# A change to a kernel

A Trainium2 kernel in raw Bass. Each change is traced through the code before it is run; then its result is given, and at the end why.

## The inputs

From the reference program:

~~~python
kernel_name = 'mk_seq_postln_d1_jaxref_r8_56b916'
_drawn_inputs = setup_inputs
def setup_inputs(seed: int=0):
    np.random.seed(seed)
    _w = jnp.asarray
    def _L0_attn_setup():
        import jax, jax.numpy as jnp
        import numpy as np
        D_MODEL = 256
        N_QUERY = 4
        N_HEAD = 8
        D_HEAD = D_MODEL // (N_QUERY * N_HEAD)
        D_KV = D_HEAD * N_HEAD
        BATCH, SEQ = (2, 256)
        key = jax.random.key(seed)
        ks = jax.random.split(key, 5)
        w_scale = 1.0 / np.sqrt(D_MODEL).astype(np.float32)
        x = jax.random.normal(ks[0], (BATCH, SEQ, D_MODEL), jnp.float32)
        Wq = jax.random.normal(ks[1], (D_MODEL, D_MODEL), jnp.float32) * w_scale
        Wk = jax.random.normal(ks[2], (D_KV, D_MODEL), jnp.float32) * w_scale
        Wv = jax.random.normal(ks[3], (D_KV, D_MODEL), jnp.float32) * w_scale
        memory = jax.random.normal(ks[4], (D_KV, D_KV), jnp.float32) * 0.02
        memory_norm = jnp.ones((D_KV, 1), jnp.float32)
        memory_weight = jnp.ones((1,), jnp.float32)
        return dict(x=x, Wq=Wq, Wk=Wk, Wv=Wv, memory=memory, memory_norm=memory_norm, memory_weight=memory_weight)
    _L0_attn_in = _L0_attn_setup()
    def _L0_ffn_setup():
        import jax, jax.numpy as jnp
        import numpy as np
        D_MODEL = 256
        D_EXPERT = 1024
        EPS = 1e-08
        def ternary_quant(w):
            scale = jnp.mean(jnp.abs(w)) + EPS
            q = jnp.clip(jnp.round(w / scale), -1.0, 1.0) * scale
            return w + jax.lax.stop_gradient(q - w)
        key = jax.random.key(seed)
        k_x, k_up, k_gate, k_down = jax.random.split(key, 4)
        std_in = 1.0 / np.sqrt(D_MODEL)
        std_exp = 1.0 / np.sqrt(D_EXPERT)
        return {'x': jax.random.normal(k_x, (4, 256, D_MODEL), dtype=jnp.float32), 'W_up': jax.random.normal(k_up, (D_EXPERT, D_MODEL), dtype=jnp.float32) * std_in, 'W_gate': jax.random.normal(k_gate, (D_EXPERT, D_MODEL), dtype=jnp.float32) * std_in, 'W_down': jax.random.normal(k_down, (D_MODEL, D_EXPERT), dtype=jnp.float32) * std_exp}
    _L0_ffn_in = _L0_ffn_setup()
    _d = {'L0_attn_x': _L0_attn_in['x'], 'L0_attn_Wq': _L0_attn_in['Wq'], 'L0_attn_Wk': _L0_attn_in['Wk'], 'L0_attn_Wv': _L0_attn_in['Wv'], 'L0_attn_memory': _L0_attn_in['memory'], 'L0_attn_memory_norm': _L0_attn_in['memory_norm'], 'L0_attn_memory_weight': _L0_attn_in['memory_weight'], 'L0_ffn_W_up': _L0_ffn_in['W_up'], 'L0_ffn_W_gate': _L0_ffn_in['W_gate'], 'L0_ffn_W_down': _L0_ffn_in['W_down']}
    _x0 = _d['L0_attn_x']
    _d['L0_attn_x'] = jax.random.normal(jax.random.fold_in(jax.random.key(seed), 1), (2, 1024, 256), dtype=_x0.dtype)
    del _x0
    return _d
def setup_inputs(seed=0):
    import zlib
    import numpy as np
    out = dict(_drawn_inputs(seed))
    spreads = {'L0_attn_memory_norm': (1.0, 0.2)}
    factors = {}
    for name, (base, spread) in spreads.items():
        noise = np.random.default_rng([zlib.crc32(name.encode()), seed]).standard_normal(out[name].shape)
        drawn = base * np.exp(spread * noise) if base else spread * noise
        out[name] = jnp.asarray(drawn.astype(out[name].dtype))
    for name, factor in factors.items():
        out[name] = (out[name] * factor).astype(out[name].dtype)
    return out
~~~

## The kernel

This version passes the check below. Parts that the changes do not touch are left out, as marked.

~~~python
from contextlib import ExitStack
import concourse.bass as bass
from concourse import mybir
F32 = mybir.dt.float32
BF16 = mybir.dt.bfloat16
FP16 = mybir.dt.float16
ALU = mybir.AluOpType
ACT = mybir.ActivationFunctionType
AX = mybir.AxisListType
P = 128
BATCH, SEQ, DM = 2, 1024, 256
NQ, NH, DH = 4, 8, 8
DKV = NH * DH
DE = 1024
SCALE = float(1.0 / (DH ** 0.5))
LN_EPS = 1e-5
Q_EPS = 1e-8
PIECES = 3
HALF = 512
CHUNKS = BATCH * SEQ // HALF
TPC = HALF // P
KC = DM // P
PROD_ROWS = PIECES * PIECES * DH
MAX_ROW = 96
ROWS = MAX_ROW + PIECES
TB = SEQ // P
HG = 4
ITERS = (SEQ // HALF) * NQ
QUADS = 4 * ITERS
TILES = TB * HG
PAIRS = HG * TPC
VW = 32
SELW = (HG - 1) * VW + VW // 2
PSLOTS = 16
JOBS = (2, 0, 1)
ER = DE // P
CONSTS = 7
FINE = 2.0 ** -11
HID = 2.0 ** -8
def attention_ffn_kernel(nc, x, Wq, Wk, Wv, memory, memory_norm, memory_weight, W_up, W_gate, W_down, out):
    with ExitStack() as ctx:
        def sb(name, shape, dt=F32):
            return ctx.enter_context(nc.sbuf_tensor(name, shape, dt))
        def sem(name):
            return ctx.enter_context(nc.semaphore(name))
# ... lines 46 to 48 left out
        kop = sb("kop", [P, BATCH, NH, SEQ], BF16)
# ... lines 50 to 53 left out
        identb = sb("identb", [P, P], BF16)
# ... lines 55 to 57 left out
        mpc = sb("mpc", [P, 2, P], BF16)
        mrow = sb("mrow", [PIECES * PAIRS, 2, P], BF16)
# ... lines 60 to 62 left out
        WT = sb("WT", [P, KC, 3 * P])
# ... lines 64 to 94 left out
        ps = ctx.enter_context(nc.psum_tensor("ps", [P, 8, HALF], F32))
        DOWN_BANKS = (6, 7)
        ACC, MISC_SLOT, SEL0 = 7, 20, 64
        MISC = 4 + MISC_SLOT % 3
        def nth(j):
            return JOBS.index(j) + 1
        def x_bank(ch, kc):
            return kc if ch < 2 else 4 + kc
        def proj_bank(ch, j):
            return ((2, 3, 4, 5), (6, 7, 4, 5), (6, 7, 5, 4), (6, 7, 5, 4))[ch][j]
        def mem_bank(ch, st):
            return st % 2 if ch == 0 else 4 + st % 2
        def slot_of(t):
            return t + (t >= MISC_SLOT)
        qd = nc.dram_tensor("q_pieces", (PIECES, BATCH, ITERS, DKV, HALF), BF16, kind="Internal").ap()
        kd = nc.dram_tensor("k_pieces", (PIECES, BATCH, DKV, SEQ), BF16, kind="Internal").ap()
        x_in = [sem(f"x_in{c}") for c in range(CHUNKS)]
        zero_rows = sem("zero_rows")
        memd_zero, w_in, mem_in, mw_in = sem("memd_zero"), sem("w_in"), sem("mem_in"), sem("mw_in")
        ident_ready, const_ready = sem("ident_ready"), sem("const_ready")
        vop_set = sem("vop_set")
        wt_ready, wt_copied = sem("wt_ready"), sem("wt_copied")
        xt_ready, xt_copied = sem("xt_ready"), sem("xt_copied")
        proj_ready, hi_done, v_done = sem("proj_ready"), sem("hi_done"), sem("v_done")
        rest_done, mid_done, lo_done = sem("rest_done"), sem("mid_done"), sem("lo_done")
        neg_done, exp_done, em_done, sig_done = sem("neg_done"), sem("exp_done"), sem("em_done"), sem("sig_done")
        pc_out = [sem(f"pc_out{j}") for j in range(3)]
        mem_ready, mem_scaled, xr_done = sem("mem_ready"), sem("mem_scaled"), sem("xr_done")
        w_step, rm_step = sem("w_step"), sem("rm_step")
        kop_in = [sem(f"kop_in{b}") for b in range(BATCH)]
        qop_in = [sem(f"qop_in{c}") for c in range(4)]
        mrow_in = [sem(f"mrow_in{c}") for c in range(4)]
        score_a, max_done = sem("score_a"), sem("max_done")
        split_step, mt_ready, mt_copied = sem("split_step"), sem("mt_ready"), sem("mt_copied")
        score_b, prob_done, pv_done = sem("score_b"), sem("prob_done"), sem("pv_done")
        acc_saved, sel_ready, rden_done, sel_used = sem("acc_saved"), sem("sel_ready"), sem("rden_done"), sem("sel_used")
        f_in, fsum_done, fsum_all, fscale_step = sem("f_in"), sem("fsum_done"), sem("fsum_all"), sem("fscale_step")
        f_in2, tern_step = sem("f_in2"), sem("tern_step")
        tt_ready, tt_copied, fine_done = sem("tt_ready"), sem("tt_copied"), sem("fine_done")
        y_done, stat_done, var_done, rstd_done = sem("y_done"), sem("stat_done"), sem("var_done"), sem("rstd_done")
        z_done, zt_ready, zhi_done, zrest_done, zp_done = sem("z_done"), sem("zt_ready"), sem("zhi_done"), sem("zrest_done"), sem("zp_done")
        up_ready, gate_ready, silu_done, hid_done = sem("up_ready"), sem("gate_ready"), sem("silu_done"), sem("hid_done")
        hhi_done, hrest_done, hlo_done = sem("hhi_done"), sem("hrest_done"), sem("hlo_done")
        down_ready, y2_done, yout_done = sem("down_ready"), sem("y2_done"), sem("yout_done")
        out_done = [sem(f"out_done{b}") for b in range(BATCH)]
        x_t = x.rearrange("b (t p) d -> p (b t) d", p=P)
        out_t = out.rearrange("b (t p) d -> p (b t) d", p=P)
        f_dram = [W_up.rearrange("(p r) d -> p (r d)", r=ER), W_gate.rearrange("(p r) d -> p (r d)", r=ER),
                  W_down.rearrange("(c p) e -> p c e", p=P)]
        def fraw_to(w):
            return fraw[:, :].rearrange("p (c e) -> p c e", c=KC) if w == 2 else fraw[:, :]
        def at(i, c, k):
            return i + (c + k) // 4, (c + k) % 4
        def is_last(i):
            return isinstance(i, int) and i == ITERS - 1
        def chunk(g):
            b, hs = g % 2, g // 2
            return b, hs, slice(TB * b + TPC * hs, TB * b + TPC * (hs + 1))
        def out_parts(g):
            return [slice(0, TPC)] if g + 1 < CHUNKS else [slice(0, 2), slice(2, TPC)]
        def zbank(g, kc):
            return (2 if g == 0 else 4) + kc
        def is_first(i, c):
            return isinstance(i, int) and 4 * i + c == 0
        def exists(i, c, k):
            return not isinstance(i, int) or 4 * i + c + k < QUADS
        def all_quads(eng, quad):
            for c in range(4):
                quad(0, c)
            with eng.Fori(1, ITERS - 1) as i:
                for c in range(4):
                    quad(i, c)
            for c in range(4):
                quad(ITERS - 1, c)
        block = ctx.enter_context(nc.Block())
        @block.sync
        def _(sp):
            sp.dma_start(wraw[:, 0:2, :], Wq.rearrange("(c p) d -> p c d", p=P)).then_inc(w_in, 16)
            sp.dma_start(wraw[0:DKV, 2, :], Wk).then_inc(w_in, 16)
            sp.dma_start(wraw[DKV:P, 2, :], Wv).then_inc(w_in, 16)
            for ch in range(CHUNKS):
                sp.dma_start(xr[:, TPC * ch:TPC * (ch + 1), :], x_t[:, TPC * ch:TPC * (ch + 1), :]).then_inc(x_in[ch], 16)
            sp.wait_ge(memd_zero, 1)
            for k in range(2):
                for src, cols in ((memory, slice(DKV * k, DKV * (k + 1))), (memory_norm, slice(P + k, P + k + 1))):
                    sp.dma_start(memd[DKV * k:DKV * (k + 1), cols], src.rearrange("(h d) m -> d h m", d=DH),
                                 allow_slow_non_contiguous=True).then_inc(mem_in, 16)
            sp.dma_start(w1[:, 0:1], memory_weight.rearrange("(o n) -> o n", o=1).broadcast_to([P, 1])).then_inc(mw_in, 16)
            def load_qop(i, c):
                b, hg = c // 2, c % 2
                for a in range(PIECES):
                    src = qd[a, b, i].rearrange("(d h) s -> d (h s)", d=DH)[:, HG * HALF * hg:HG * HALF * (hg + 1)]
                    rows = slice(DH * PIECES * a, DH * PIECES * (a + 1))
                    sp.dma_start(qop[rows, c, :, :].rearrange("r h s -> r (h s)"),
                                 src.unsqueeze(0).broadcast_to([PIECES, DH, HG * HALF])).then_inc(qop_in[c], 16)
            def load_kop(b):
                sp.wait_ge(pc_out[2], 32 * (b + 1))
                for a in range(PIECES):
                    rows = slice(DH * PIECES * a, DH * PIECES * (a + 1))
                    sp.dma_start(kop[rows, b, :, :].rearrange("r h t -> r (h t)"),
                                 kd[:, b].rearrange("k (d h) t -> k d (h t)", d=DH)).then_inc(kop_in[b], 16)
            for ch in range(CHUNKS):
                b, hs = ch // 2, ch % 2
                if ch == 0:
                    sp.wait_ge(zero_rows, 2)
                for j in JOBS:
                    sp.wait_ge(lo_done, 3 * ch + nth(j))
                    if j == 1 and hs == 1:
                        load_kop(b)
                    if j < 2:
                        dst = qd[:, b, hs * NQ + 2 * j:hs * NQ + 2 * j + 2].rearrange("a n f s -> (n f) a s")
                        sp.dma_start(dst, pcs[j][:, :, :]).then_inc(pc_out[j], 16)
                    else:
                        dst = kd[:, b, :, hs * HALF:(hs + 1) * HALF].rearrange("a f s -> f a s")
                        sp.dma_start(dst, pcs[2][0:DKV, :, :]).then_inc(pc_out[j], 16)
                if ch == 0:
                    sp.wait_ge(pc_out[0], 16)
                    load_qop(0, 0)
                if ch == 1:
                    load_qop(0, 1)
                if ch == 2:
                    sp.wait_ge(pc_out[0], 16 * 3)
                    load_qop(0, 2)
            for j in range(2):
                sp.wait_ge(pc_out[j], 16 * CHUNKS)
            def move_max(i, c):
                sp.wait_ge(mt_copied, 4 * i + c + 1)
                sp.dma_start(qop[MAX_ROW:ROWS, c, :, :].rearrange("a h s -> a (h s)"), mrow[:, c % 2, :]).then_inc(mrow_in[c], 16)
            def quad(i, c):
                if exists(i, c, 3):
                    if not is_first(i, c):
                        sp.wait_ge(score_b, TILES * (4 * i + c))
                    load_qop(*at(i, c, 3))
                if exists(i, c, 1):
                    move_max(*at(i, c, 1))
            move_max(0, 0)
            all_quads(sp, quad)
            for g in range(CHUNKS):
                b, _, tiles = chunk(g)
                for sts in out_parts(g):
                    sp.wait_ge(yout_done, TPC * g + sts.stop)
                    sp.dma_start(out_t[:, tiles, :][:, sts, :], yout[:, b, sts, :]).then_inc(out_done[b], 16)
            sp.wait_ge(out_done[0], 16 * 2)
            sp.wait_ge(out_done[1], 16 * 3)
        @block.gpsimd
        def _(pool):
# ... lines 241 to 245 left out
            pool.memset(memd[:, :], 0.0).then_inc(memd_zero, 1)
            pool.tensor_copy(identb[:, :], identf[:, :]).then_inc(const_ready, 1)
            pool.memset(ones[:, :], 1.0).then_inc(const_ready, 1)
            pool.memset(negexp[:, :], -0.5).then_inc(const_ready, 1)
            pool.memset(mpc[:, :, :], 0.0).then_inc(const_ready, 1)
            pool.memset(zeros[:, :], 0.0).then_inc(const_ready, 1)
            pool.memset(coarse[:, :], 1.0 / FINE).then_inc(const_ready, 1)
            pool.wait_ge(const_ready, CONSTS - 1)
            pool.memset(kop[MAX_ROW:ROWS, :, :, :], 1.0).then_inc(const_ready, 1)
            def set_vop(b):
                pool.memset(vop[:, b, :, :, DH:DH + 1], 1.0).then_inc(vop_set, 1)
                pool.memset(vop[:, b, :, :, DH + 1:VW], 0.0).then_inc(vop_set, 1)
            pool.wait_ge(const_ready, CONSTS)
            set_vop(0)
            def add_mem(ch):
                for st in range(TPC):
                    n = TPC * ch + st
                    pool.wait_ge(mem_scaled, n + 1)
                    pool.tensor_tensor(xr[:, n, :], xr[:, n, :], amem[:, n % 2, :], ALU.add).then_inc(xr_done, 1)
            def split_max(i, c):
                q = 4 * i + c
                if not (isinstance(i, int) and q < 2):
                    pool.wait_ge(mt_ready, q - 1)
                pool.wait_ge(max_done, PAIRS * (q + 1))
                m, pc = mx[:, c % 2, :], mpc[:, c % 2, :]
                pool.tensor_tensor(pc[:, 0:PAIRS], m, zeros[:, :], ALU.add).then_inc(split_step, 1)
                pool.wait_ge(split_step, 4 * q + 1)
                pool.tensor_tensor(mrest[:, :], m, pc[:, 0:PAIRS], ALU.subtract).then_inc(split_step, 1)
                pool.wait_ge(split_step, 4 * q + 2)
                pool.tensor_tensor(pc[:, PAIRS:2 * PAIRS], mrest[:, :], zeros[:, :], ALU.add).then_inc(split_step, 1)
                pool.wait_ge(split_step, 4 * q + 3)
                pool.tensor_tensor(pc[:, 2 * PAIRS:3 * PAIRS], mrest[:, :], pc[:, PAIRS:2 * PAIRS], ALU.subtract).then_inc(split_step, 1)
            for ch in range(CHUNKS):
                for j in JOBS:
                    np_ = P if j < 2 else DKV
                    pool.wait_ge(mid_done, 3 * ch + nth(j))
                    pool.tensor_tensor(pcs[j][0:np_, 2, :], rest[j][0:np_, :], pcs[j][0:np_, 1, :], ALU.subtract).then_inc(lo_done, 1)
                if ch == 1:
                    add_mem(0)
                    add_mem(1)
                if ch == 3:
                    split_max(0, 0)
                if ch > 1:
                    add_mem(ch)
            def ternary(w, part):
                if part == 0:
                    pool.wait_ge(f_in2, 16 * (w + 1))
                    pool.tensor_scalar(tneg[:, :], fraw[:, :], wscale[:, w, 2:3], None, ALU.is_lt).then_inc(tern_step, 1)
                    pool.tensor_scalar(tern[:, w, :], fraw[:, :], wscale[:, w, 1:2], None, ALU.is_gt).then_inc(tern_step, 1)
                else:
                    pool.wait_ge(tern_step, 3 * w + 2)
                    pool.tensor_tensor(tern[:, w, :], tern[:, w, :], tneg[:, :], ALU.subtract).then_inc(tern_step, 1)
                    pool.wait_ge(tern_step, 3 * w + 3)
            def quad(i, c):
                if exists(i, c, 1):
                    split_max(*at(i, c, 1))
                if isinstance(i, int) and i == 0:
                    if c == 0:
                        pool.wait_ge(fscale_step, 3)
                    ternary(c // 2, c % 2)
                if is_last(i) and c < 2:
                    ternary(2, c)
            set_vop(1)
            all_quads(pool, quad)
            def rsqrt(n):
                pool.wait_ge(var_done, n + 1)
                pool.tensor_tensor(rstd[:, :], rstd[:, :], negexp[:, 0:TPC], ALU.pow).then_inc(rstd_done, 1)
            def low_pieces(g):
                for kc in range(KC):
                    pool.wait_ge(zrest_done, KC * g + kc + 1)
                    pool.tensor_tensor(zp[:, g % 2, 1, kc, :], zc[:, kc, :], coarse[:, :].broadcast_to([P, HALF]), ALU.mult).then_inc(zp_done, 1)
            def low_hidden(g, rs):
                for rr in rs:
                    n = ER * g + rr
                    pool.wait_ge(hrest_done, n + 1)
                    pool.tensor_tensor(hp[:, g % 2, 1, rr, :], hid[n % 3][:, :], coarse[:, :].broadcast_to([P, HALF]), ALU.mult).then_inc(hlo_done, 1)
# ... lines 322 to 335 left out
        def _(act):
            act.dma_start(fraw_to(0), f_dram[0]).then_inc(f_in, 16)
            for kc in range(KC):
                act.wait_ge(wt_ready, kc + 1)
                nc.scalar.activation(WT[:, kc, 0:DM + DKV].rearrange("p (n d h) -> p n h d", d=DH, h=NH),
                                     ps[:, kc, 0:DM + DKV].rearrange("p (n h d) -> p n h d", d=DH, h=NH), ACT.Copy).then_inc(wt_copied, 1)
                nc.scalar.activation(WT[:, kc, DM + DKV:3 * P], ps[:, kc, DM + DKV:3 * P], ACT.Copy).then_inc(wt_copied, 1)
            def copy_x(ch):
                for kc in range(KC):
                    act.wait_ge(xt_ready, KC * ch + kc + 1)
                    if ch >= 2:
                        act.wait_ge(proj_ready, 4 * (ch - 1))
                    nc.scalar.activation(xT[:, kc, ch % 2, :], ps[:, x_bank(ch, kc), :], ACT.Copy).then_inc(xt_copied, 1)
            def sum_weight(w):
                act.wait_ge(f_in, 16 * (w + 1))
                nc.scalar.activation(tern[:, w, :], fraw[:, :], ACT.Abs, accum_out=wsum[:, w:w + 1]).then_inc(fsum_done, 1)
                act.wait_ge(fsum_done, w + 1)
                if w < 2:
                    act.dma_start(fraw_to(w + 1), f_dram[w + 1]).then_inc(f_in, 16)
# ... lines 355 to 388 left out
            def high_pieces(g):
                for kc in range(KC):
                    act.wait_ge(zt_ready, KC * g + kc + 1)
                    if g >= 2:
                        act.wait_ge(gate_ready, ER * (g - 1))
                    nc.scalar.activation(zp[:, g % 2, 0, kc, :], ps[:, zbank(g, kc), :], ACT.Copy).then_inc(zhi_done, 1)
            def save_acc(i, c):
                q = 4 * i + c
                act.wait_ge(pv_done, TILES * (q + 1))
                if not (isinstance(i, int) and q < 2):
                    act.wait_ge(sel_ready, q - 1)
                nc.scalar.activation(acc_sb[:, c % 2, :], ps[:, ACC, :], ACT.Copy).then_inc(acc_saved, 1)
# ... lines 401 to 418 left out
            def high_hidden(n):
                g = n // ER
                act.wait_ge(hid_done, n + 1)
                if g >= 2:
                    act.wait_ge(down_ready, 2 * (g - 1))
                nc.scalar.activation(hp[:, g % 2, 0, n % ER, :], hid[n % 3][:, :], ACT.Copy).then_inc(hhi_done, 1)
# ... lines 425 to 438 left out
        def _(dve):
            v = nc.vector
            v.memset(qop[64:MAX_ROW, :, :, :].rearrange("r c h s -> r (c h s)").bitcast(F32), 0.0).then_inc(zero_rows, 1)
            v.memset(kop[64:MAX_ROW, :, :, :].rearrange("r b h s -> r (b h s)").bitcast(F32), 0.0).then_inc(zero_rows, 1)
            def memory_weight_sigmoid():
                dve.wait_ge(w_step, 1)
                v.tensor_scalar(w1[:, 1:2], w1[:, 1:2], 1.0, None, ALU.add).then_inc(w_step, 1)
                dve.wait_ge(w_step, 2)
                v.reciprocal(w1[:, 2:3], w1[:, 1:2]).then_inc(w_step, 1)
                dve.wait_ge(w_step, 3)
                v.tensor_scalar(w1[:, 3:4], w1[:, 2:3], -1.0, 1.0, ALU.mult, ALU.add).then_inc(w_step, 1)
                dve.wait_ge(mem_in, 64)
                v.tensor_scalar(memd[:, 0:P], memd[:, 0:P], w1[:, 2:3], None, ALU.mult).then_inc(w_step, 1)
            def scale_mem(ch, st):
                n = TPC * ch + st
                num = ps[:, mem_bank(ch, st), 0:260].rearrange("p (f c) -> p f c", f=2)
                dve.wait_ge(mem_ready, n + 1)
                rm = rmem[:, n % 2, :].rearrange("p (f m) -> p f m", f=2)
                v.reciprocal(rm, num[:, :, P:P + 2]).then_inc(rm_step, 1)
                dve.wait_ge(rm_step, n + 1)
                if n >= 2:
                    dve.wait_ge(xr_done, n - 1)
                v.tensor_tensor(amem[:, n % 2, :].rearrange("p (f m k) -> p f m k", f=2, m=2),
                                num[:, :, 0:P].rearrange("p f (m k) -> p f m k", m=2),
                                rm.unsqueeze(3).broadcast_to([P, 2, 2, DKV]), ALU.mult).then_inc(mem_scaled, 1)
            def take_rest(ch, j):
                np_ = P if j < 2 else DKV
                dve.wait_ge(hi_done, 3 * ch + nth(j))
                if ch:
                    dve.wait_ge(lo_done, 3 * (ch - 1) + nth(j))
                v.tensor_tensor(rest[j][0:np_, :], ps[0:np_, proj_bank(ch, j), :], pcs[j][0:np_, 0, :], ALU.subtract).then_inc(rest_done, 1)
            def elu(ch):
                for j in range(2):
                    dve.wait_ge(exp_done, 2 * ch + j + 1)
                    v.tensor_scalar(elu_e[j][:, :], elu_e[j][:, :], -1.0, None, ALU.add).then_inc(em_done, 1)
                for j in range(2):
                    dve.wait_ge(em_done, 2 * ch + j + 1)
                    v.scalar_tensor_tensor(out=sig[j][:, :], in0=ps[:, proj_bank(ch, j), :], scalar=0.0, in1=elu_e[j][:, :],
                                           op0=ALU.max, op1=ALU.add).then_inc(sig_done, 1)
            def take_max(i, c, pairs):
                q = 4 * i + c
                for p in pairs:
                    dve.wait_ge(score_a, PAIRS * q + p + 1)
                    if p == 0 and not (isinstance(i, int) and q < 2):
                        dve.wait_ge(split_step, 4 * (q - 1))
                    v.tensor_reduce(mx[:, c % 2, p:p + 1], ps[:, 2 * (p % 2):2 * (p % 2) + 2, :],
                                    AX.XY, ALU.max, negate=True).then_inc(max_done, 1)
            def early_max(k):
                take_max(0, k // PAIRS, [k % PAIRS])
            def copy_mt(i, c):
                q = 4 * i + c
                dve.wait_ge(mt_ready, q + 1)
                if not (isinstance(i, int) and q < 2):
                    if isinstance(i, int) and i == 0:
                        dve.wait_ge(mrow_in[(c - 2) % 4], 16)
                    elif c >= 2:
                        dve.wait_ge(mrow_in[c - 2], 16 * (i + 1))
                    else:
                        dve.wait_ge(mrow_in[c + 2], 16 * i)
                v.tensor_copy(mrow[:, c % 2, :], ps[0:PIECES * PAIRS, MISC, 0:P // 2].bitcast(BF16)).then_inc(mt_copied, 1)
            def normalize(i, c):
                q = 4 * i + c
                sel = ps[:, MISC, SEL0:SEL0 + TPC * SELW].rearrange("p (t h w) -> p t h w", t=TPC, w=VW // 2)[:, :, 0:2 * HG - 1:2, :]
                dve.wait_ge(sel_ready, q + 1)
                v.reciprocal(rden[:, :, :], sel[:, :, :, DH]).then_inc(rden_done, 1)
                dve.wait_ge(rden_done, q + 1)
                v.tensor_tensor(attn[:, i, c // 2, :, HG * DH * (c % 2):HG * DH * (c % 2 + 1)].rearrange("p t (h d) -> p t h d", h=HG),
                                sel[:, :, :, 0:DH], rden[:, :, :].unsqueeze(3).broadcast_to([P, TPC, HG, DH]),
                                ALU.mult).then_inc(sel_used, 1)
            def quad(i, c):
                split = MISC_SLOT // 2 - HG * TPC // 2
                if exists(i, c, 1):
                    take_max(*at(i, c, 1), range(PAIRS // 2, PAIRS))
                if exists(i, c, 2):
                    take_max(*at(i, c, 2), range(0, split))
                if exists(i, c, 1):
                    copy_mt(*at(i, c, 1))
                if not is_first(i, c):
                    normalize(*at(i, c, -1))
                if exists(i, c, 2):
                    take_max(*at(i, c, 2), range(split, PAIRS // 2))
                if is_last(i) and c == 2:
                    copy_weights(0, 4)
# ... lines 522 to 527 left out
            def copy_weights(k, n):
                for k in range(k, k + n):
                    dve.wait_ge(tt_ready, k + 1)
                    if k < 4:
                        dst, fine = upT[:, k // 2, k % 2, :], upT_fine[:, k // 2, k % 2, :]
                    else:
                        dst, fine = (t[:, 4 * (k - 4):4 * (k - 3), :].rearrange("p r d -> p (r d)") for t in (downT, downT_fine))
                    v.tensor_copy(dst, ps[:, k % 4, :].bitcast(BF16)).then_inc(tt_copied, 1)
                    dve.wait_ge(tt_copied, k + 1)
                    v.tensor_scalar(fine, dst, FINE, None, ALU.mult).then_inc(fine_done, 1)
            def norm_stats(n, y, sts):
                before = 8 * n if n < 8 else 8 * n - 4
                for st in sts:
                    v.bn_stats(stat[:, st, :], y[:, st, :]).then_inc(stat_done, 1)
                dve.wait_ge(stat_done, before + len(sts))
                for st in sts:
                    v.bn_aggr(mv[:, st, :], stat[:, st, :]).then_inc(stat_done, 1)
                dve.wait_ge(stat_done, before + 2 * len(sts))
                v.tensor_scalar(rstd[:, :], mv[:, :, 1], LN_EPS, None, ALU.add).then_inc(var_done, 1)
            def norm_apply(n, y, dst, done, sts):
                dve.wait_ge(rstd_done, n + 1)
                for st in sts:
                    v.tensor_scalar(dst[:, st, :], y[:, st, :], mv[:, st, 0:1], rstd[:, st:st + 1],
                                    ALU.subtract, ALU.mult).then_inc(done, 1)
            def add_attention(g):
                b, hs, tiles = chunk(g)
                y = xr[:, tiles, :]
                dve.wait_ge(sel_used, (30, 30, 31, QUADS)[g])
                for st in range(TPC):
                    yt = y[:, st, :].rearrange("p (n k) -> p n k", n=NQ)
                    v.scalar_tensor_tensor(out=yt, in0=attn[:, NQ * hs:NQ * (hs + 1), b, st, :], scalar=w1[:, 3:4], in1=yt,
                                           op0=ALU.mult, op1=ALU.add).then_inc(y_done, 1)
            def attention_stats(g):
                dve.wait_ge(y_done, TPC * (g + 1))
                norm_stats(g, xr[:, chunk(g)[2], :], range(TPC))
            def attention_apply(g):
                y = xr[:, chunk(g)[2], :]
                norm_apply(g, y, y, z_done, range(TPC))
            def norm_attention(g):
                add_attention(g)
                attention_stats(g)
                attention_apply(g)
            def rest_pieces(g):
                for kc in range(KC):
                    dve.wait_ge(zhi_done, KC * g + kc + 1)
                    if g:
                        dve.wait_ge(zp_done, KC * g)
                    v.tensor_tensor(zc[:, kc, :], ps[:, zbank(g, kc), :], zp[:, g % 2, 0, kc, :], ALU.subtract).then_inc(zrest_done, 1)
            def make_hidden(n):
                if n < ER * CHUNKS:
                    dve.wait_ge(gate_ready, n + 1)
                    dve.wait_ge(silu_done, n + 1)
                    if n >= 3:
                        dve.wait_ge(hlo_done, n - 2)
                    v.scalar_tensor_tensor(out=hid[n % 3][:, :], in0=ps[:, 2 + n % 2, :], scalar=hscale[:, 2:3],
                                           in1=silu[n % 2][:, :], op0=ALU.mult, op1=ALU.mult).then_inc(hid_done, 1)
                if n:
                    dve.wait_ge(hhi_done, n)
                    v.tensor_tensor(hid[(n - 1) % 3][:, :], hid[(n - 1) % 3][:, :], hp[:, (n - 1) // ER % 2, 0, (n - 1) % ER, :],
                                    ALU.subtract).then_inc(hrest_done, 1)
            def add_down(g, h):
                _, _, tiles = chunk(g)
                dve.wait_ge(down_ready, 2 * g + h + 1)
                zh = xr[:, tiles, :][:, 2 * h:2 * h + 2, :]
                product = ps[:, DOWN_BANKS[h], :].rearrange("p (t d) -> p t d", t=2) if g + 1 < CHUNKS else ps[:, 4 + 2 * h:6 + 2 * h, 0:DM]
                v.scalar_tensor_tensor(out=zh, in0=product,
                                       scalar=hscale[:, 3:4], in1=zh,
                                       op0=ALU.mult, op1=ALU.add).then_inc(y2_done, 1)
            def out_stats(g, sts):
                dve.wait_ge(y2_done, 2 * g + sts.stop // 2)
                norm_stats(CHUNKS + g + (sts.start > 0), xr[:, chunk(g)[2], :], range(sts.start, sts.stop))
            def out_apply(g, sts):
                b, _, tiles = chunk(g)
                if g >= 2:
                    dve.wait_ge(out_done[b], 16)
                norm_apply(CHUNKS + g + (sts.start > 0), xr[:, tiles, :], yout[:, b, :, :], yout_done, range(sts.start, sts.stop))
            for j in JOBS:
                take_rest(0, j)
            memory_weight_sigmoid()
            elu(0)
            for j in JOBS:
                take_rest(1, j)
            for st in range(TPC):
                scale_mem(0, st)
            elu(1)
            early_max(0)
            for st in range(TPC):
                early_max(1 + st)
                scale_mem(1, st)
            for k in (5, 6, 7):
                early_max(k)
            for p, j in enumerate(JOBS):
                early_max(8 + p)
                take_rest(2, j)
            early_max(11)
            early_max(12)
            elu(2)
            for st in range(TPC):
                if st:
                    early_max(12 + st)
                scale_mem(2, st)
            for k in (16, 17, 18):
                early_max(k)
            for p, j in enumerate(JOBS):
                early_max(19 + p)
                take_rest(3, j)
            early_max(22)
            early_max(23)
            elu(3)
            for st in range(TPC):
                scale_mem(3, st)
                if st == 0:
                    copy_mt(0, 0)
                if st == 2:
                    dve.wait_ge(fsum_all, 1)
                    v.tensor_scalar(wscale[:, :, 0], ps[:, MISC, 0:3], 1.0 / (DE * DM), Q_EPS, ALU.mult, ALU.add).then_inc(fscale_step, 1)
            dve.wait_ge(fscale_step, 1)
            v.tensor_scalar(wscale[:, :, 1], wscale[:, :, 0], 0.5, None, ALU.mult).then_inc(fscale_step, 1)
            v.tensor_scalar(wscale[:, :, 2], wscale[:, :, 0], -0.5, None, ALU.mult).then_inc(fscale_step, 1)
            v.reciprocal(hscale[:, 0:1], wscale[:, 0, 0:1]).then_inc(fscale_step, 1)
            v.tensor_tensor(hscale[:, 1:2], wscale[:, 0, 0:1], wscale[:, 1, 0:1], ALU.mult).then_inc(fscale_step, 1)
            dve.wait_ge(fscale_step, 5)
            v.tensor_scalar(hscale[:, 2:3], hscale[:, 0:1], HID, None, ALU.mult).then_inc(fscale_step, 1)
            v.tensor_scalar(hscale[:, 3:4], hscale[:, 1:2], wscale[:, 2, 0:1], 1.0 / HID, ALU.mult, ALU.mult).then_inc(fscale_step, 1)
            all_quads(dve, quad)
            full = slice(0, TPC)
            dve.wait_ge(fscale_step, 7)
            for g in range(CHUNKS):
# ... lines 656 to 683 left out
        def _(pe):
# ... lines 685 to 690 left out
            def read_memory(ch, st):
                n = TPC * ch + st
                if st == 0:
                    pe.wait_ge(w_step, 5)
                    pe.wait_ge(sig_done, 2 * ch + 2)
                if ch and st == 0:
                    pe.wait_ge(rest_done, 3 * ch + 3)
                    pe.wait_ge(v_done, ch + 1)
                elif n >= 2:
                    pe.wait_ge(mem_scaled, n - 1)
                for f in range(2):
                    last = pe.matmul(ps[:, mem_bank(ch, st), 130 * f:130 * (f + 1)], sig[f][:, P * st:P * (st + 1)],
                                     memd[:, :], start=True, stop=True)
                last.then_inc(mem_ready, 1)
            def turn_x(ch, kc):
                pe.wait_ge(x_in[ch], 16)
                if ch == 0:
                    pe.wait_ge(wt_copied, 2 * (kc + 1))
                elif ch == 1:
                    pe.wait_ge(xt_copied, kc + 1)
                else:
                    pe.wait_ge(mem_scaled, TPC * ch)
                for st in range(TPC):
                    last = pe.transpose(ps[:, x_bank(ch, kc), P * st:P * (st + 1)], xr[:, TPC * ch + st, P * kc:P * (kc + 1)], identf[:, :])
                last.then_inc(xt_ready, 1)
            def project(ch, j):
                np_ = P if j < 2 else DKV
                if nth(j) == 1:
                    pe.wait_ge(xt_copied, KC * (ch + 1))
                if j < 2 and ch >= 2:
                    pe.wait_ge(sig_done, 2 * (ch - 1) + j + 1)
                if j == 2 and ch == 1:
                    pe.wait_ge(rest_done, 3)
                for kc in range(KC):
                    last = pe.matmul(ps[0:np_, proj_bank(ch, j), :], WT[:, kc, P * j:P * j + np_], xT[:, kc, ch % 2, :],
                                     start=(kc == 0), stop=(kc == KC - 1))
                last.then_inc(proj_ready, 1)
            def project_v(ch):
                if ch == 1:
                    pe.wait_ge(v_done, 1)
                for st in range(TPC):
                    for kc in range(KC):
                        last = pe.matmul(ps[:, proj_bank(ch, 3), DKV * st:DKV * (st + 1)], xT[:, kc, ch % 2, P * st:P * (st + 1)],
                                         WT[:, kc, 2 * P + DKV:3 * P], start=(kc == 0), stop=(kc == KC - 1))
                last.then_inc(proj_ready, 1)
            def max_scores(i, c, pairs):
                q, b, hg = 4 * i + c, c // 2, c % 2
                for p in pairs:
                    j, st = p // TPC, p % TPC
                    if p == 0:
                        pe.wait_ge(qop_in[c], 16 * PIECES * (i + 1))
                        if isinstance(i, int) and i == 0 and c % 2 == 0:
                            pe.wait_ge(kop_in[b], 16 * PIECES)
                    if not (is_first(i, c) and p < 2):
                        pe.wait_ge(max_done, PAIRS * q + p - 1)
                    for half in range(2):
                        last = pe.matmul(ps[:, 2 * (p % 2) + half, :], qop[0:MAX_ROW, c, j, P * st:P * (st + 1)],
                                         kop[0:MAX_ROW, b, HG * hg + j, HALF * half:HALF * (half + 1)], start=True, stop=True)
                    last.then_inc(score_a, 1)
            def early_scores(k):
                max_scores(0, k // PAIRS, [k % PAIRS])
            def turn_max(i, c):
                q = 4 * i + c
                pe.wait_ge(split_step, 4 * (q + 1))
                pe.transpose(ps[:, MISC, 0:P // 2].bitcast(BF16), mpc[:, c % 2, :], identb[:, :]).then_inc(mt_ready, 1)
            def misc_read(i, c):
                if exists(i, c, 1):
                    pe.wait_ge(mt_copied, 4 * i + c + 2)
                if not is_first(i, c):
                    pe.wait_ge(sel_used, 4 * i + c)
            def scores(i, c, t):
                q, b, hg, tb, j = 4 * i + c, c // 2, c % 2, t // HG, t % HG
                if t == 0:
                    pe.wait_ge(mrow_in[c], 16 * (i + 1))
                before = slot_of(t) - 3
                if before == MISC_SLOT:
                    misc_read(i, c)
                elif before >= 0 or not is_first(i, c):
                    pe.wait_ge(prob_done, TILES * q + before + 1 - (before > MISC_SLOT))
                pe.matmul(ps[:, 4 + slot_of(t) % 3, :], kop[0:ROWS, b, HG * hg + j, P * tb:P * (tb + 1)],
                          qop[0:ROWS, c, j, :], start=True, stop=True).then_inc(score_b, 1)
            def times_v(i, c, tb):
                q, b, hg = 4 * i + c, c // 2, c % 2
                if tb == 0:
                    if not is_first(i, c):
                        pe.wait_ge(acc_saved, q)
                    if isinstance(i, int) and i == 0 and c % 2 == 0:
                        pe.wait_ge(vop_set, 2 * (b + 1))
                for j in range(HG):
                    t = HG * tb + j
                    pe.wait_ge(prob_done, TILES * q + t + 1)
                    pe.matmul(ps[VW * j:VW * (j + 1), ACC, :], vop[:, b, tb, HG * hg + j, :], prob[:, t % PSLOTS, :],
                              start=(tb == 0), stop=(tb == TB - 1)).then_inc(pv_done, 1)
            def down_last(g):
                pe.wait_ge(y2_done, 2 * g)
                pe.wait_ge(zrest_done, KC * CHUNKS)
                for r in range(ER):
                    pe.wait_ge(hlo_done, ER * g + r + 1)
                    for st in range(TPC):
                        for e, wt in ((0, downT), (1, downT_fine)):
                            last = pe.matmul(ps[:, 4 + st, 0:DM], hp[:, g % 2, e, r, P * st:P * (st + 1)], wt[:, r, :],
                                             start=(r == 0 and e == 0), stop=(r == ER - 1 and e == 1))
                        if r == ER - 1 and st % 2:
                            last.then_inc(down_ready, 1)
            def select(i, c):
                q = 4 * i + c
                pe.wait_ge(acc_saved, q + 1)
                for st in range(TPC):
                    last = pe.transpose(ps[:, MISC, SEL0 + SELW * st:SEL0 + SELW * (st + 1)],
                                        acc_sb[0:SELW, c % 2, P * st:P * (st + 1)], identf[0:SELW, 0:SELW])
                last.then_inc(sel_ready, 1)
# ... lines 802 to 828 left out
            def turn_up_gate(w):
                pe.wait_ge(tern_step, 9)
                pe.wait_ge(max_done, PAIRS * QUADS)
                for kc in range(KC):
                    for r in range(ER):
                        last = pe.transpose(ps[:, KC * w + kc, :].bitcast(BF16)[:, P * r:P * (r + 1)],
                                            tern[:, w, DM * r + P * kc:DM * r + P * (kc + 1)], identb[:, :])
                    last.then_inc(tt_ready, 1)
            def turn_down():
                pe.wait_ge(tt_copied, 2)
                tdown = tern[:, 2, :].rearrange("p (k e r) -> p k e r", k=KC, r=ER)
                for h in range(2):
                    for r in range(4):
                        for kc in range(KC):
                            last = pe.transpose(ps[:, h, :].bitcast(BF16)[:, DM * r + P * kc:DM * r + P * (kc + 1)],
                                                tdown[:, kc, :, 4 * h + r], identb[:, :])
                    last.then_inc(tt_ready, 1)
            def turn_rows(g):
                _, _, tiles = chunk(g)
                pe.wait_ge(z_done, TPC * (g + 1))
                if g == 0:
                    pe.wait_ge(tt_copied, 4)
                elif g > 1:
                    pe.wait_ge(zrest_done, KC * g)
                for kc in range(KC):
                    for st in range(TPC):
                        last = pe.transpose(ps[:, zbank(g, kc), P * st:P * (st + 1)],
                                            xr[:, tiles, :][:, st, P * kc:P * (kc + 1)], identf[:, :])
                    last.then_inc(zt_ready, 1)
# ... lines 858 to 887 left out
            for ch in range(2):
                for kc in range(KC):
                    turn_x(ch, kc)
                for j in JOBS:
                    project(ch, j)
                project_v(ch)
            for st in range(TPC):
                read_memory(0, st)
            pe.wait_ge(mem_scaled, TPC)
            pe.wait_ge(sig_done, 2)
            early_scores(0)
            for st in range(TPC):
                early_scores(1 + st)
                read_memory(1, st)
            for kc in range(KC):
                early_scores(5 + kc)
                turn_x(2, kc)
            for p, j in enumerate(JOBS):
                early_scores(7 + p)
                project(2, j)
            early_scores(10)
            project_v(2)
            early_scores(11)
            for st in range(TPC):
                early_scores(12 + st)
                read_memory(2, st)
            for kc in range(KC):
                early_scores(16 + kc)
                turn_x(3, kc)
            for p, j in enumerate(JOBS):
                early_scores(18 + p)
                project(3, j)
            early_scores(21)
            project_v(3)
            early_scores(22)
            early_scores(23)
            for st in range(TPC):
                read_memory(3, st)
                if st == 0:
                    pe.wait_ge(const_ready, CONSTS)
                    turn_max(0, 0)
                if st == 2:
                    pe.wait_ge(mt_copied, 1)
                    pe.wait_ge(fsum_done, 3)
                    pe.matmul(ps[:, MISC, 0:3], ones[:, :], wsum[:, :], start=True, stop=True).then_inc(fsum_all, 1)
            pe.wait_ge(fscale_step, 1)
            pe.wait_ge(mem_scaled, TPC * CHUNKS)
            all_quads(pe, quad)
            times_v(ITERS - 1, 3, TB - 1)
            pe.wait_ge(prob_done, TILES * QUADS)
            for g in range(CHUNKS):
                up_gate(g, range(0, 4))
# ... lines 940 to 947 left out
_INS = ["L0_attn_x", "L0_attn_Wq", "L0_attn_Wk", "L0_attn_Wv", "L0_attn_memory", "L0_attn_memory_norm",
        "L0_attn_memory_weight", "L0_ffn_W_up", "L0_ffn_W_gate", "L0_ffn_W_down"]
def kernel(**inputs):
# ... lines 951 to 956 left out
    for name in _INS:
        a = _np.ascontiguousarray(inputs[name])
        arrays[f"in_{name}"] = a
        args.append(nc.dram_tensor(f"in_{name}", a.shape, _mybir.dt.from_np(a.dtype), kind="ExternalInput").ap())
    args.append(nc.dram_tensor("out_0", (2, 1024, 256), _mybir.dt.float32, kind="ExternalOutput").ap())
# ... lines 962 to 965 left out
~~~

## The check

Each version is built for the chip and then run in the instruction-level simulator with its race detector on. The run must end, and the outputs must be finite and agree with the reference within bounds. A version can fail by a data race, a semaphore race, a deadlock, NaN or inf, wrong values, a read of memory that it has not written, or a refusal by the build. The simulator fills memory that was never written with NaN and refuses most reads of bytes that still belong to an earlier tile. The race detector takes semaphore waits and drains, with what follows from them, as order. Queue order serves between TensorE's matmuls and transposes, except in the row-tile case below; on another engine it does not order a compute instruction's write after an earlier compute instruction's read, whatever the distance. It also counts as data races, when nothing orders them, two engines on one PSUM bank and 32-partition quadrant, reads included; two matmuls from different row tiles of one tiling mode into one bank and quadrant; and two Pool instructions in which different Q7 cores both read or both write the same 16 partitions, the cores being counted from each operand's start partition. A wait on an engine's compute instruction covers its earlier compute instructions. Most reads of SBUF or PSUM bytes last written under another tensor's name are refused, padding included.

## Change 1, to the kernel above

~~~diff
--- before.py
+++ after.py
@@ -189,10 +189,11 @@
                                  src.unsqueeze(0).broadcast_to([PIECES, DH, HG * HALF])).then_inc(qop_in[c], 16)
             def load_kop(b):
                 sp.wait_ge(pc_out[2], 32 * (b + 1))
-                for a in range(PIECES):
-                    rows = slice(DH * PIECES * a, DH * PIECES * (a + 1))
-                    sp.dma_start(kop[rows, b, :, :].rearrange("r h t -> r (h t)"),
-                                 kd[:, b].rearrange("k (d h) t -> k d (h t)", d=DH)).then_inc(kop_in[b], 16)
+                for hg in range(NH // HG):
+                    src = kd[:, b].rearrange("k (d h) t -> k d (h t)", d=DH)[:, :, HG * SEQ * hg:HG * SEQ * (hg + 1)]
+                    for a in range(PIECES):
+                        rows = slice(DH * PIECES * a, DH * PIECES * (a + 1))
+                        sp.dma_start(kop[rows, b, HG * hg:HG * (hg + 1), :].rearrange("r h t -> r (h t)"), src).then_inc(kop_in[b], 16)
             for ch in range(CHUNKS):
                 b, hs = ch // 2, ch % 2
                 if ch == 0:
@@ -276,6 +277,8 @@
                 pool.wait_ge(split_step, 4 * q + 3)
                 pool.tensor_tensor(pc[:, 2 * PAIRS:3 * PAIRS], mrest[:, :], pc[:, PAIRS:2 * PAIRS], ALU.subtract).then_inc(split_step, 1)
             for ch in range(CHUNKS):
+                if ch == 3:
+                    split_max(0, 0)
                 for j in JOBS:
                     np_ = P if j < 2 else DKV
                     pool.wait_ge(mid_done, 3 * ch + nth(j))
@@ -283,8 +286,6 @@
                 if ch == 1:
                     add_mem(0)
                     add_mem(1)
-                if ch == 3:
-                    split_max(0, 0)
                 if ch > 1:
                     add_mem(ch)
             def ternary(w, part):
@@ -485,7 +486,7 @@
                                     AX.XY, ALU.max, negate=True).then_inc(max_done, 1)
             def early_max(k):
                 take_max(0, k // PAIRS, [k % PAIRS])
-            def copy_mt(i, c):
+            def copy_mt(i, c, bank=MISC):
                 q = 4 * i + c
                 dve.wait_ge(mt_ready, q + 1)
                 if not (isinstance(i, int) and q < 2):
@@ -495,7 +496,7 @@
                         dve.wait_ge(mrow_in[c - 2], 16 * (i + 1))
                     else:
                         dve.wait_ge(mrow_in[c + 2], 16 * i)
-                v.tensor_copy(mrow[:, c % 2, :], ps[0:PIECES * PAIRS, MISC, 0:P // 2].bitcast(BF16)).then_inc(mt_copied, 1)
+                v.tensor_copy(mrow[:, c % 2, :], ps[0:PIECES * PAIRS, bank, 0:P // 2].bitcast(BF16)).then_inc(mt_copied, 1)
             def normalize(i, c):
                 q = 4 * i + c
                 sel = ps[:, MISC, SEL0:SEL0 + TPC * SELW].rearrange("p (t h w) -> p t h w", t=TPC, w=VW // 2)[:, :, 0:2 * HG - 1:2, :]
@@ -623,22 +624,20 @@
             early_max(12)
             elu(2)
             for st in range(TPC):
-                if st:
-                    early_max(12 + st)
+                early_max(13 + st)
                 scale_mem(2, st)
-            for k in (16, 17, 18):
-                early_max(k)
+            early_max(17)
+            copy_mt(0, 0, 2)
+            early_max(18)
             for p, j in enumerate(JOBS):
+                take_rest(3, j)
                 early_max(19 + p)
-                take_rest(3, j)
             early_max(22)
+            elu(3)
             early_max(23)
-            elu(3)
             for st in range(TPC):
                 scale_mem(3, st)
                 if st == 0:
-                    copy_mt(0, 0)
-                if st == 2:
                     dve.wait_ge(fsum_all, 1)
                     v.tensor_scalar(wscale[:, :, 0], ps[:, MISC, 0:3], 1.0 / (DE * DM), Q_EPS, ALU.mult, ALU.add).then_inc(fscale_step, 1)
             dve.wait_ge(fscale_step, 1)
@@ -739,8 +738,8 @@
                     j, st = p // TPC, p % TPC
                     if p == 0:
                         pe.wait_ge(qop_in[c], 16 * PIECES * (i + 1))
-                        if isinstance(i, int) and i == 0 and c % 2 == 0:
-                            pe.wait_ge(kop_in[b], 16 * PIECES)
+                        if isinstance(i, int) and i == 0:
+                            pe.wait_ge(kop_in[b], 16 * PIECES * (hg + 1))
                     if not (is_first(i, c) and p < 2):
                         pe.wait_ge(max_done, PAIRS * q + p - 1)
                     for half in range(2):
@@ -749,10 +748,10 @@
                     last.then_inc(score_a, 1)
             def early_scores(k):
                 max_scores(0, k // PAIRS, [k % PAIRS])
-            def turn_max(i, c):
+            def turn_max(i, c, bank=MISC):
                 q = 4 * i + c
                 pe.wait_ge(split_step, 4 * (q + 1))
-                pe.transpose(ps[:, MISC, 0:P // 2].bitcast(BF16), mpc[:, c % 2, :], identb[:, :]).then_inc(mt_ready, 1)
+                pe.transpose(ps[:, bank, 0:P // 2].bitcast(BF16), mpc[:, c % 2, :], identb[:, :]).then_inc(mt_ready, 1)
             def misc_read(i, c):
                 if exists(i, c, 1):
                     pe.wait_ge(mt_copied, 4 * i + c + 2)
@@ -908,26 +907,29 @@
             early_scores(10)
             project_v(2)
             early_scores(11)
+            early_scores(12)
             for st in range(TPC):
-                early_scores(12 + st)
+                early_scores(13 + st)
                 read_memory(2, st)
+            early_scores(17)
             for kc in range(KC):
-                early_scores(16 + kc)
                 turn_x(3, kc)
-            for p, j in enumerate(JOBS):
-                early_scores(18 + p)
-                project(3, j)
-            early_scores(21)
+            early_scores(18)
+            pe.wait_ge(const_ready, CONSTS)
+            pe.wait_ge(max_done, 18)
+            turn_max(0, 0, 2)
+            project(3, JOBS[0])
+            pe.wait_ge(mt_copied, 1)
+            early_scores(19)
+            for p in (1, 2):
+                project(3, JOBS[p])
+                early_scores(19 + p)
             project_v(3)
             early_scores(22)
             early_scores(23)
             for st in range(TPC):
                 read_memory(3, st)
                 if st == 0:
-                    pe.wait_ge(const_ready, CONSTS)
-                    turn_max(0, 0)
-                if st == 2:
-                    pe.wait_ge(mt_copied, 1)
                     pe.wait_ge(fsum_done, 3)
                     pe.matmul(ps[:, MISC, 0:3], ones[:, :], wsum[:, :], start=True, stop=True).then_inc(fsum_all, 1)
             pe.wait_ge(fscale_step, 1)
~~~

### Trace

1. Hunks in order.
 - `load_kop`: three DMAs per batch become six of 4096 columns (`hg` 0, then 1), all on `kop_in[b]`.
 - Pool: `split_max(0, 0)` moves to the head of trip ch=3.
 - `copy_mt` and `turn_max` gain `bank=MISC`.
 - DVE prologue: `early_max`, `take_rest`, `elu` reordered; `copy_mt(0, 0, 2)` follows `early_max(17)`; the `fsum_all` read moves to st=0.
 - `max_scores`: the `kop_in[b]` wait is now 48·(hg+1) for each c at i=0.
 - PE prologue: scores run one ahead; `turn_max(0, 0, 2)` follows score 18; the weight-sum matmul moves to st=0.

2. Shapes of the split load. HG=4, SEQ=1024, so the source slices are columns 0:4096 and 4096:8192 of a [3, 8, 8192] view. The destination `kop[rows, b, 4*hg:4*(hg+1), :]` has 24 rows by 4096. Head h lands at column h·1024 as before. The six DMAs cover rows 0–71 and all eight heads. The rows at 64–71 were zeroed earlier under `zero_rows`, which SP waits for at ch=0. Addresses agree.

3. Values on `kop_in`. Each batch now gives 6·16 = 96.
 - c=0 or 2: hg=0, wait 48.
 - c=1 or 3: hg=1, wait 96.
 - Later i: no wait; the earlier ones cover it.
 
 All thresholds are reachable.

4. Does 48 mean the first three DMAs landed? The loop body is only `sp.dma_start(kop[...], src).then_inc(kop_in[b], 16)`; between hg=0's third DMA and hg=1's first there is no SP wait. The one wait, `sp.wait_ge(pc_out[2], 32 * (b + 1))`, precedes all six. All six can therefore be in flight on one semaphore. The Trainium skill's DMA page says a DMA's 16 increments come from engines that finish independently, that completion is not FIFO per issuing engine, and that with two DMAs in flight on one semaphore a wait for the earlier can pass on the later one's increments. For example, 40 from hg=0 and 8 from hg=1 make 48 with hg=0 unfinished.

5. Could something on PE keep hg=1's increments behind the wait? `early_scores(0)` performs `pe.wait_ge(kop_in[b], 16 * PIECES * (hg + 1))` with hg=0. SP issues hg=1 without consulting PE: no `score_a`, `max_done` or other semaphore stands between. The increments of hg=1 are concurrent with the wait at 48. Before the change, the only threshold was 48 out of a total of 48, so every increment was needed. The wait at 96 still has that property; the wait at 48 does not, for both b=0 and b=1.

6. Are other multi-DMA semaphores comparable? `qop_in[c]` gets 48 per load, and the next load into the same c is held by `score_b`. `f_in` is reissued only after a wait. These advance in closed groups, so they do not supply an order for `kop_in`.

7. Does the reorder deadlock first? PE score k needs `max_done >= k-1`.
 - Score 12 needs 11, score 13 needs 12 (`early_max(11)`); both maxima precede DVE's `elu(2)`.
 - In the loop at st=3, score 16 needs 15, given by `early_max(14)` at st=1; `early_max(16)` needs score 16, issued before `read_memory(2,3)`.
 - Score 17 needs 16 and score 18 needs 17; `early_max(15)` and `early_max(16)` come before `scale_mem(2,3)`, whose `mem_ready` PE has given.
 - `turn_x(3, kc)` needs `mem_scaled` 12, from `scale_mem(2,3)`.
 - PE then waits `max_done` 18, given by `early_max(17)`, with score 17 already issued.
 
 No cycle here.

8. `turn_max(0,0,2)` needs `split_step` 4. Pool's `split_max` at ch=3 waits `max_done` 16, behind only ch=2 work, of which `add_mem(2)` needs `mem_scaled` 12. DVE waits `mt_ready` 1 in `copy_mt`, after `early_max(17)`, so PE is not blocked. Then PE issues `project(3, 2)` and waits `mt_copied` 1, which DVE gives without that projection. Closed.

9. Bank 2. Score 17 has p=1, banks 2 and 3; its reader finishes at `max_done` 18, which PE waits for before the transpose. Score 18 uses banks 0 and 1. Score 19 uses 2 and 3 and follows `mt_copied` 1. Projections of ch=3 use 5, 6, 7, 4. `copy_mt` reads rows 0–47 of bytes the transpose wrote. No bank clash.

10. Tail. DVE `take_rest(3, j)` before `early_max(19+p)` matches PE: projection 2, score 19; projection 0, score 20; projection 1, score 21. Score 20 needs `max_done` 19 (`early_max(18)`); 21 needs 20; 22 needs 21; 23 needs 22, which `early_max(21)` gives before `elu(3)`. `project_v(3)` precedes score 22. Pool's ch=3 low pieces follow a `split_max` that needs none of them. ACT's order is partly left out.

11. Weight sum at st=0 writes bank 6 (MISC), also the bank of ch=3's projection 0. `read_memory(3,0)` has waited `sig_done` 8 and `rest_done` 12, which cover DVE's reads there and ACT's Relu and high copy. DVE reads the result after `fsum_all`, while `read_memory` uses banks 4 and 5. The dropped `mt_copied` wait is supplied earlier at score 19. Nothing opens.

12. Weighing. Shapes, banks and progress close in the printed lines. The wait at 48 on `kop_in[0]`, with hg=1's DMAs unordered against it, stands on every schedule as an ambiguous wait, and is met at the first score. Its consequence, an unordered read of `kop`, is the same fault seen as data; the first form is the semaphore one. The forecast is a semaphore race.

Verdict before the run: it fails with a semaphore race (chance of passing: 6 in 100).

### Result

The version failed with a semaphore race.

~~~text
SemaphoreRace: PE (I-3898) waits for semaphore $134 kop_in0 >= 48, which can be met by SP (I-82) (incremented it to 16), SP (I-83) (incremented it to 32), SP (I-84) (incremented it to 48) and also by SP (I-85) (incremented it to 64), SP (I-86) (incremented it to 80), SP (I-87) (incremented it to 96): on hardware the wait may pass after either.
~~~

## Trying a fix

Steps 4 and 5 found this: the message's wait, `kop_in0 >= 48`, can pass on I-85 to I-87 (`hg=1`) instead of I-82 to I-84 (`hg=0`). Each half needs its own semaphore, so every wait needs its full total; this keeps the split load unserialized, for both batches.

~~~diff
--- before.py
+++ after.py
@@ -122,5 +122,5 @@
         mem_ready, mem_scaled, xr_done = sem("mem_ready"), sem("mem_scaled"), sem("xr_done")
         w_step, rm_step = sem("w_step"), sem("rm_step")
-        kop_in = [sem(f"kop_in{b}") for b in range(BATCH)]
+        kop_in = [sem(f"kop_in{c}") for c in range(BATCH * NH // HG)]
         qop_in = [sem(f"qop_in{c}") for c in range(4)]
         mrow_in = [sem(f"mrow_in{c}") for c in range(4)]
@@ -194,5 +194,5 @@
                     for a in range(PIECES):
                         rows = slice(DH * PIECES * a, DH * PIECES * (a + 1))
-                        sp.dma_start(kop[rows, b, HG * hg:HG * (hg + 1), :].rearrange("r h t -> r (h t)"), src).then_inc(kop_in[b], 16)
+                        sp.dma_start(kop[rows, b, HG * hg:HG * (hg + 1), :].rearrange("r h t -> r (h t)"), src).then_inc(kop_in[2 * b + hg], 16)
             for ch in range(CHUNKS):
                 b, hs = ch // 2, ch % 2
@@ -740,5 +740,5 @@
                         pe.wait_ge(qop_in[c], 16 * PIECES * (i + 1))
                         if isinstance(i, int) and i == 0:
-                            pe.wait_ge(kop_in[b], 16 * PIECES * (hg + 1))
+                            pe.wait_ge(kop_in[c], 16 * PIECES)
                     if not (is_first(i, c) and p < 2):
                         pe.wait_ge(max_done, PAIRS * q + p - 1)
~~~

Each of the four semaphores gets exactly three DMAs, 48 in all, and its wait asks for 48; `c` equals `2 * b + hg`, so producer and consumer indices agree. The patch needs two more semaphores, and an unprinted use of `kop_in` could break. The larger risk is a fault of the reordered prologue that the first one hid, likely in ACT's unprinted order around the weight sums; the printed waits close, so a pass is expected. Chance of passing: 86 in 100.

The patched version passed the check.

The run confirms the cure in the simulator; the patched version was not run on a chip. Each wait now asks for all that its own three DMAs give, for both batches. No order is added, the six loads of a batch may still overlap, and no part of the change is given up; the price is two more semaphores. The reordered prologue passed as part of the whole, so no hunk of it is proven alone. The forecast's remark on ACT's weight sums was a guess at left-out lines.

## Why change 1 failed

A wait for a count is sound when every increment that could reach it early is one it needs, or is ordered after the wait or after the increments it counted. The race detector's message names a wait that breaks this rule; the Trainium skill's DMA page gives the hardware ground. Before the change the threshold was the batch's whole total. A chip could let PE read `kop` rows of heads 0–3 before they land; that harm was not run.

The trace in hindsight. Steps 4 and 5 decided it and hold: the first found no wait between the two groups of DMAs, the second nothing on PE that holds back the later group, and a sound wait at the full total. The message bears this out for batch 0; batch 1, which it does not name, follows by the same arithmetic. The patched version keeps the reordered prologue, the bank 2 transpose and the moved weight sum, so its pass supports steps 7 to 11, for the simulator only. Step 10 rested partly on ACT lines left out, as it said.

To carry over. When a load is split into several DMAs that share one semaphore, check for each wait that every increment it does not count is ordered after the wait or after the increments it counts. Where one is not, wait for the full total, add such an order, or give each separately awaited group its own semaphore.
